# A change to a kernel

A Trainium2 kernel in raw Bass. Each change is traced through the code before it is run; then its result is given, and at the end why.

## The inputs

From the reference program:

~~~python
kernel_name = 'mk_dlrm_tower_d1_rec_r8_26dd7d'
~~~

The reference program's inputs, by name, type and shape:

~~~text
r_dense_features: float32 [512, 128]
ids: int32 [512, 26]
tbl_0: float32 [1250, 128]
tbl_1: float32 [1250, 128]
tbl_2: float32 [12500, 128]
tbl_3: float32 [1000, 128]
tbl_4: float32 [1000, 128]
tbl_5: float32 [1250, 128]
tbl_6: float32 [125000, 128]
tbl_7: float32 [1250, 128]
tbl_8: float32 [1000, 128]
tbl_9: float32 [1250, 128]
tbl_10: float32 [1000, 128]
tbl_11: float32 [1000, 128]
tbl_12: float32 [1250, 128]
tbl_13: float32 [12500, 128]
tbl_14: float32 [1000, 128]
tbl_15: float32 [1250, 128]
tbl_16: float32 [12500, 128]
tbl_17: float32 [1000, 128]
tbl_18: float32 [12500, 128]
tbl_19: float32 [1000, 128]
tbl_20: float32 [1000, 128]
tbl_21: float32 [12500, 128]
tbl_22: float32 [12500, 128]
tbl_23: float32 [12500, 128]
tbl_24: float32 [1000, 128]
tbl_25: float32 [1000, 128]
W_top1: float32 [607, 512]
b_top1: float32 [512]
W_top2: float32 [512, 256]
b_top2: float32 [256]
W_top3: float32 [256, 1]
~~~

## The kernel

This version passes the check below.

~~~python
from contextlib import ExitStack
import numpy as np
import concourse.bass as bass
from concourse import mybir
ALU = mybir.AluOpType
ACT = mybir.ActivationFunctionType
F32 = mybir.dt.float32
F32R = mybir.dt.float32r
BF16 = mybir.dt.bfloat16
I32 = mybir.dt.int32
I16 = mybir.dt.int16
P = 128
B = 512
D = 128
F = 26
N = F + 1
NPAD = 32
RUN = 4
TILES = B // P
BANK = 512
H1, H2 = 512, 256
M1, M2 = H1 // P, H2 // P
ONEHOT_TABLES = [4, 10, 11, 17, 19, 20, 24, 25, 3, 0, 8, 14]
VP = 125
CHUNKS = [8] * 9 + [10] + [8] * 2
CH = max(CHUNKS)
SIZES = sorted(set(CHUNKS))
FIRST_COLUMN = {c: sum(x + 1 for x in SIZES if x < c) for c in SIZES}
ROW_COLUMNS = sum(c + 1 for c in SIZES)
UNITS = [[0], [1, 2], [3, 4], [5, 6], [7, 8], [9], [10, 11]]
UNIT_OF = [u for u, members in enumerate(UNITS) for _ in members]
COMPARED = [CHUNKS[members[0]] - 1 for members in UNITS]
BEFORE_UNIT = [sum(COMPARED[:u]) for u in range(len(UNITS))]
UNIT_RING = 2
IDROW_RING = 3
SLOTS = max(CHUNKS[members[0]] * len(members) for members in UNITS)
assert sum(UNITS, []) == list(range(len(CHUNKS))) and all(len({CHUNKS[h] for h in m}) == 1 for m in UNITS)
LOW_BEFORE = []
_owed = []
for _u, _members in enumerate(UNITS):
    _end = COMPARED[_u]
    _places = {_c: [(h, half) for h in _owed] for half, _c in enumerate((3, 4))}
    for _c, half in ((4 if _u == 1 else _end, 0), (_end, 1)):
        _places[_c] = _places.get(_c, []) + [(_members[0], half)]
    LOW_BEFORE.append(_places)
    _owed = _members[1:]
LOW_AT_END = [(h, half) for h in _owed for half in range(2)]
VP_A = VP // 16 * 16
NOH = len(ONEHOT_TABLES)
TABLE_RING = 4
WORK_RING = 2
ROWS_RING = 2
COLUMNS = [[(0, B)]] * (NOH - 1) + [[(0, P), (P, B)]]
PIECES = NOH + 1
GATHERED = [f for f in range(F) if f not in ONEHOT_TABLES]
SOURCES = [f + 1 for f in GATHERED]
GROUP_SIZES = [4, 4, 3, 3]
GROUP_STARTS = [sum(GROUP_SIZES[:i]) for i in range(len(GROUP_SIZES))]
GROUPS = [(t, SOURCES[i:i + k]) for t in range(TILES) for i, k in zip(GROUP_STARTS, GROUP_SIZES)]
assert sum(GROUP_SIZES) == len(SOURCES)
AFTER_LOOKUP = [[], [], [], [0], [1], [2], [3], [4], [5], [6, 7], [8], []]
IN_GRAM = [9]
IN_GAP = []
BEFORE_GRAM = [[], [], []]
AFTER_LAYER2 = [[10, 11, 12], [13, 14, 15], []]
ORDER = sum(AFTER_LOOKUP, []) + IN_GRAM + IN_GAP
for _t in range(TILES - 1):
    ORDER += BEFORE_GRAM[_t] + AFTER_LAYER2[_t]
assert ORDER == list(range(len(GROUPS)))
GROUPS_UP_TO = [sum(t <= tile for t, _ in GROUPS) for tile in range(TILES)]
WARM_UP = 13
HIGH, LOW = PARTS = range(2)
def rounded(h, half):
    return h + 1 + (half if h == 0 else 1)
TRI = 3
TRIANGLE = []
_at = 0
for _i in range(0, N, TRI):
    TRIANGLE.append((_i, N - 1 - _i, _at))
    _at += TRI * (N - 1 - _i)
ZC = -(-_at // P)
ZUSED = _at
FIRST_COPIES = sum(at < P for _, _, at in TRIANGLE)
FIRST_ROWS = FIRST_COPIES * TRI
BY_VECTOR = len(TRIANGLE) - 2
def runs(features):
    out = []
    for slot, n in enumerate(features):
        if out and out[-1][1] + out[-1][2] == n:
            out[-1][2] += 1
        else:
            out.append([slot, n, 1])
    return out
def packed_w1(w1):
    first_row = [D + sum(N - 1 - a for a in range(i)) for i in range(N)]
    packed = np.zeros((ZC * P, H1), w1.dtype)
    for i, length, at in TRIANGLE:
        for u in range(TRI):
            left = N - 1 - (i + u)
            packed[at + u * length:at + u * length + left] = w1[first_row[i + u]:first_row[i + u] + left]
    chunks = list(packed.reshape(ZC, P, H1)) + [w1[0:D], w1[w1.shape[0] - D:]]
    return np.ascontiguousarray(np.stack(chunks, axis=1))
def build(nc, dense_by_column, ids, ids_by_table, tables, w1, w2, columns, identity, out):
    with ExitStack() as ctx:
        def sb(name, shape, dt):
            return ctx.enter_context(nc.sbuf_tensor(name, shape, dt))
        def sem(name):
            return ctx.enter_context(nc.semaphore(name))
        ident_sb = sb("ident_sb", [P, P], F32)
        row_id = sb("row_id", [P, ROW_COLUMNS], F32)
        distance = sb("distance", [VP, 2, B], F32)
        first_abs = sb("first_abs", [P, 1], F32)
        ident = ident_sb[:, :]
        zeros = sb("zeros", [P, BANK], BF16)
        ids_sb = sb("ids_sb", [P, TILES, F], I32)
        dense_sb = sb("dense_sb", [D, B], F32)
        rows_sb = sb("rows_sb", [P, ROWS_RING, len(GATHERED), D], F32)
        xt = sb("xt", [P, B // RUN, N, RUN], F32)
        table_sb = sb("table_sb", [P, TABLE_RING, CH * D], F32)
        parts_sb = [sb(f"part{i}_sb", [VP, WORK_RING, CH * D], F32R) for i in PARTS]
        idrow = sb("idrow", [P, IDROW_RING, 2, B], I16)
        onehot = sb("onehot", [VP, UNIT_RING, SLOTS, B], F32R)
        zz = table_sb[:, 0, 0:(N + 1) * NPAD].rearrange("p (m n) -> p m n", n=NPAD)
        z = table_sb[:, 1, 0:ZC * P]
        zt = table_sb[:, 1, ZC * P:3 * ZC * P].rearrange("p (t c b) -> p t c b", t=2, c=ZC)
        h1 = table_sb[:, 2, 0:2 * H1].rearrange("p (t m b) -> p t m b", t=2, m=M1)
        h2 = table_sb[:, 3, 0:TILES * H2].rearrange("p (t m b) -> p t m b", t=TILES, m=M2)
        w1_sb = sb("w1_sb", [P, ZC + 2, H1], F32)
        w1d = sb("w1d", [P, H1], F32)
        w2_sb = sb("w2_sb", [P, M1, H2], F32)
        columns_sb = sb("columns_sb", [P, M1 + 2 * M2], F32)
        b1_sb = columns_sb[:, 0:M1]
        b2_sb = columns_sb[:, M1:M1 + M2]
        w3_sb = columns_sb[:, M1 + M2:M1 + 2 * M2]
        y_sb = sb("y_sb", [P, P], F32)
        def bank(name, banks=1):
            return ctx.enter_context(nc.psum_tensor(name, [P, banks, BANK], F32))
        ps_a = bank("ps_a", 2)
        ps_rows = bank("ps_rows", 2)
        ps_gram = bank("ps_gram", 2)
        ps_z = bank("ps_z")
        ps_h2 = bank("ps_h2")
        SPB = NPAD // 2
        ids_landed = sem("ids_landed")
        ident_landed = sem("ident_landed")
        row_id_ready = sem("row_id_ready")
        dense_landed = sem("dense_landed")
        w1_landed = sem("w1_landed")
        layers_landed = sem("layers_landed")
        idrow_landed = [sem(f"idrow_landed{i}") for i in range(IDROW_RING)]
        table_landed = [sem(f"table_landed{i}") for i in range(TABLE_RING)]
        group_landed = [sem(f"group_landed{g}") for g in range(len(GROUPS))]
        zeros_ready = sem("zeros_ready")
        gram_zeroed = sem("gram_zeroed")
        w1d_summed = sem("w1d_summed")
        onehot_ready = sem("onehot_ready")
        last_onehot_ready = sem("last_onehot_ready")
        dense_copied = sem("dense_copied")
        distance_ready = sem("distance_ready")
        part_ready = [sem(f"part{i}_ready") for i in PARTS]
        lookup_done = sem("lookup_done")
        lookup_copied = sem("lookup_copied")
        group_turned = sem("group_turned")
        group_copied = sem("group_copied")
        gram_done = sem("gram_done")
        blocks_turned = sem("blocks_turned")
        first_chunk_packed = sem("first_chunk_packed")
        triangle_packed = sem("triangle_packed")
        z_turned = sem("z_turned")
        z_copied = sem("z_copied")
        h1_done = sem("h1_done")
        h1_low_ready = sem("h1_low_ready")
        h1_high_ready = sem("h1_high_ready")
        h2_done = sem("h2_done")
        h2_ready = sem("h2_ready")
        y_done = sem("y_done")
        y_copied = sem("y_copied")
        stored = sem("stored")
        def unit_onehot(u, c):
            members = UNITS[u]
            chunks = CHUNKS[members[0]]
            slots = onehot[:, u % UNIT_RING, 0:len(members) * chunks, :]
            return slots.rearrange("p (i c) b -> p i c b", c=chunks)[:, :, c, :]
        def diagonal(i, length):
            flat, step = zz[:, :, :].rearrange("p m n -> p (m n)"), NPAD + 1
            first = i * step + 1
            return flat[:, first:first + TRI * step].rearrange("p (r l) -> p r l", r=TRI)[:, :, 0:length]
        def z_bank(t, c):
            return ps_rows[:, 0, :] if t == TILES - 1 and c == 0 else ps_z[:, 0, :]
        def h2_block(t, m):
            return ps_rows[:, 1, 0:P] if t == TILES - 1 and m == M2 - 1 else ps_h2[:, 0, m * P:(m + 1) * P]
        def y_row(t):
            return ps_h2[NPAD * t:NPAD * t + 1, 0, H2:H2 + P]
        def load_ids(queue, u):
            first, n = UNITS[u][0], len(UNITS[u])
            queue.dma_start(idrow[:, u % IDROW_RING, 0:n, :], ids_by_table[:, first:first + n, :]) \
                 .then_inc(idrow_landed[u % IDROW_RING], 16)
        def load_first_table(queue, a, b):
            n = CHUNKS[0] * D
            rows = tables[ONEHOT_TABLES[0]].rearrange("(p c) d -> p (c d)", c=CHUNKS[0])
            queue.dma_start(table_sb[a:b, 0, 0:n], rows[a:b, :]).then_inc(table_landed[0], 16)
        block = ctx.enter_context(nc.Block())
        @block.sync
        def _(sp):
            def load_table(h):
                s, f = h % TABLE_RING, ONEHOT_TABLES[h]
                u = UNIT_OF[h]
                if h == UNITS[u][0]:
                    if u >= IDROW_RING:
                        sp.wait_ge(onehot_ready, BEFORE_UNIT[u - IDROW_RING] + COMPARED[u - IDROW_RING])
                        sp.wait_ge(distance_ready, u - IDROW_RING + 1)
                    load_ids(sp, u)
                if h >= TABLE_RING:
                    sp.wait_ge(part_ready[LOW], 2 * (h - TABLE_RING + 1))
                n = CHUNKS[h] * D
                rows = tables[f].rearrange("(p c) d -> p (c d)", c=CHUNKS[h])
                sp.dma_start(table_sb[0:VP_A, s, 0:n], rows[0:VP_A, :]).then_inc(table_landed[s], 16)
                sp.dma_start(table_sb[VP_A:VP, s, 0:n], rows[VP_A:VP, :]).then_inc(table_landed[s], 16)
            sp.dma_start(ids_sb[:, :, :], ids).then_inc(ids_landed, 16)
            load_first_table(sp, 0, VP_A)
            sp.wait_ge(idrow_landed[0], 16)
            for h in range(1, TABLE_RING):
                load_table(h)
            sp.dma_start(dense_sb[:, :], dense_by_column).then_inc(dense_landed, 16)
            sp.dma_start(ident_sb[:, :], identity).then_inc(ident_landed, 16)
            for h in range(TABLE_RING, NOH):
                load_table(h)
            sp.dma_start(w1_sb[:, :, :], w1).then_inc(w1_landed, 16)
            sp.dma_start(w2_sb[:, :, :], w2).then_inc(layers_landed, 16)
            sp.dma_start(columns_sb[:, :], columns).then_inc(layers_landed, 16)
            sp.wait_ge(y_copied, TILES)
            sp.dma_start(out.rearrange("(t p) o -> t (o p)", p=P), y_sb[0:P:NPAD, :]).then_inc(stored, 16)
            sp.wait_ge(stored, 16)
        @block.gpsimd
        def _(pool):
            for c in SIZES:
                first = FIRST_COLUMN[c]
                pool.iota(row_id[:, first:first + c], [[1, c]], base=0, channel_multiplier=c,
                          allow_small_or_imprecise_dtypes=True).then_inc(row_id_ready, 1)
                pool.iota(row_id[:, first + c:first + c + 1], [[1, 1]], base=1 - c, channel_multiplier=-c,
                          allow_small_or_imprecise_dtypes=True).then_inc(row_id_ready, 1)
            pool.wait_ge(ids_landed, 16)
            for g, (t, features) in enumerate(GROUPS):
                if t >= ROWS_RING and t != GROUPS[g - 1][0]:
                    pool.wait_ge(group_turned, GROUPS_UP_TO[t - ROWS_RING])
                for n in features:
                    f = n - 1
                    pool.indirect_dma_start(
                        rows_sb[:, t % ROWS_RING, GATHERED.index(f), :], None, tables[f],
                        bass.IndirectOffsetOnAxis(ids_sb[:, t, f:f + 1], 0),
                    ).then_inc(group_landed[g], 16)
        @block.tensor
        def _(pe):
            def lookup(h, piece=0):
                w, chunks, u = h % WORK_RING, CHUNKS[h], UNIT_OF[h]
                member = h - UNITS[u][0]
                a, b = COLUMNS[h][piece]
                if h + piece >= 2:
                    pe.wait_ge(lookup_copied, h + piece - 1)
                for half in range(2):
                    for part in PARTS:
                        if part == HIGH:
                            pe.wait_ge(part_ready[HIGH], rounded(h, half))
                        else:
                            pe.wait_ge(part_ready[LOW], 2 * h + 1 + half)
                        for c in range(half * chunks // 2, (half + 1) * chunks // 2):
                            if part == HIGH and c < chunks - 1:
                                pe.wait_ge(onehot_ready, BEFORE_UNIT[u] + c + 1)
                            elif part == HIGH:
                                pe.wait_ge(last_onehot_ready, u + 1)
                            last = pe.matmul(ps_a[:, (h + piece) % 2, a:b], parts_sb[part][:, w, c * D:(c + 1) * D],
                                             unit_onehot(u, c)[:, member, a:b], start=(part == HIGH and c == 0),
                                             stop=(part == LOW and c == chunks - 1))
                last.then_inc(lookup_done, 1)
            def turn_group(g):
                t, features = GROUPS[g]
                if g >= 2:
                    pe.wait_ge(group_copied, g - 1)
                if g == 0:
                    pe.wait_ge(ident_landed, 16)
                pe.wait_ge(group_landed[g], 16 * len(features))
                for slot, n in enumerate(features):
                    last = pe.transpose(ps_rows[:, g % 2, slot * P:(slot + 1) * P],
                                        rows_sb[:, t % ROWS_RING, GATHERED.index(n - 1), :], ident)
                last.then_inc(group_turned, 1)
            def gram(t, half):
                if half == 0:
                    pe.wait_ge(group_copied, GROUPS_UP_TO[t])
                    pe.wait_ge(lookup_copied, PIECES if t else NOH)
                    if t == 0:
                        pe.wait_ge(dense_copied, 1)
                        pe.wait_ge(gram_zeroed, 1)
                    else:
                        pe.wait_ge(blocks_turned, t)
                for s in range(SPB):
                    for j in range(P // NPAD):
                        b = t * P + j * NPAD + half * SPB + s
                        x = xt[:, b // RUN, :, b % RUN]
                        last = pe.matmul(ps_gram[j * NPAD:j * NPAD + N, half, s * N:(s + 1) * N], x, x,
                                         start=True, stop=True)
                if half == 1:
                    last.then_inc(gram_done, 1)
            def turn_z(t, chunks):
                if t < TILES - 1:
                    pe.wait_ge(triangle_packed, t + 1)
                elif 0 in chunks:
                    pe.wait_ge(first_chunk_packed, 1)
                else:
                    pe.wait_ge(triangle_packed, t + 2)
                if t:
                    pe.wait_ge(z_copied, t)
                for c in chunks:
                    last = pe.transpose(z_bank(t, c)[:, c * P:(c + 1) * P], z[:, c * P:(c + 1) * P], ident)
                last.then_inc(z_turned, 1)
            def layer1_dense(t, k):
                if t == 0 and k == 0:
                    pe.wait_ge(w1d_summed, 1)
                    pe.wait_ge(lookup_copied, PIECES)
                elif t:
                    pe.wait_ge(h1_high_ready if k else h1_low_ready, t)
                for m in range(2 * k, 2 * k + 2):
                    pe.matmul(ps_a[:, m // 2, (m % 2) * P:(m % 2 + 1) * P], w1d[:, m * P:(m + 1) * P],
                              dense_sb[:, t * P:(t + 1) * P], start=(m % 2 == 0), stop=False, skip_group_check=True)
            def layer1_pairs(t, k, chunks=range(ZC)):
                if k == 0:
                    if t == 0:
                        pe.wait_ge(w1_landed, 16)
                    pe.wait_ge(z_copied, t + 1 + (t == TILES - 1 and ZC - 1 in chunks))
                for m in range(2 * k, 2 * k + 2):
                    for c in chunks:
                        last = pe.matmul(ps_a[:, k, (m % 2) * P:(m % 2 + 1) * P], w1_sb[:, c, m * P:(m + 1) * P],
                                         zt[:, t % 2, c, :], start=False, stop=(c == ZC - 1), skip_group_check=True)
                if ZC - 1 in chunks:
                    last.then_inc(h1_done, 1)
            def layer2(t, half):
                if half == 0:
                    pe.wait_ge(layers_landed, 32)
                    if t:
                        pe.wait_ge(h2_ready, M2 * t)
                    pe.wait_ge(h1_low_ready, t + 1)
                for k in range(1, M1) if half else range(1):
                    if k == M1 // 2:
                        pe.wait_ge(h1_high_ready, t + 1)
                    for m in range(M2):
                        last = pe.matmul(ps_h2[:, 0, m * P:(m + 1) * P], w2_sb[:, k, m * P:(m + 1) * P], h1[:, t % 2, k, :],
                                         start=(k == 0 and m == 0), stop=(k == M1 - 1), skip_group_check=True)
                if half:
                    last.then_inc(h2_done, 1)
            def layer2_last():
                t = TILES - 1
                pe.wait_ge(y_copied, t)
                for half, ready in enumerate((h1_low_ready, h1_high_ready)):
                    pe.wait_ge(ready, t + 1)
                    for m in range(M2):
                        for k in range(half * M1 // 2, (half + 1) * M1 // 2):
                            last = pe.matmul(h2_block(t, m), w2_sb[:, k, m * P:(m + 1) * P], h1[:, t % 2, k, :],
                                             start=(k == 0), stop=(k == M1 - 1))
                        if half:
                            last.then_inc(h2_done, 1)
            def layer3(tiles):
                for k in range(M2):
                    if tiles[-1] == TILES - 1:
                        pe.wait_ge(h2_ready, M2 * (TILES - 1) + k + 1)
                    elif k == 0:
                        pe.wait_ge(h2_ready, M2 * (tiles[-1] + 1))
                    for t in tiles:
                        last = pe.matmul(y_row(t), w3_sb[:, k:k + 1], h2[:, t, k, :],
                                         start=(k == 0), stop=(k == M2 - 1))
                last.then_inc(y_done, 1)
            pe.wait_ge(zeros_ready, 1)
            for _ in range(WARM_UP):
                pe.matmul(ps_z[:, 0, :], zeros[:, 0:P], zeros[:, :], start=True, stop=True)
            for h in range(NOH):
                lookup(h)
                for g in AFTER_LOOKUP[h]:
                    turn_group(g)
            gram(0, 0)
            for g in IN_GRAM:
                turn_group(g)
            gram(0, 1)
            lookup(NOH - 1, 1)
            for g in IN_GAP:
                turn_group(g)
            turn_z(0, range(ZC))
            for k in range(2):
                layer1_dense(0, k)
            for t in range(TILES - 1):
                layer1_pairs(t, 0)
                for g in BEFORE_GRAM[t]:
                    turn_group(g)
                gram(t + 1, 0)
                layer1_pairs(t, 1)
                gram(t + 1, 1)
                for half in range(2):
                    layer2(t, half)
                for g in AFTER_LAYER2[t]:
                    turn_group(g)
                if t < TILES - 2:
                    layer1_dense(t + 1, 0)
                    turn_z(t + 1, range(ZC))
                    layer1_dense(t + 1, 1)
            t = TILES - 1
            for k in range(2):
                layer1_dense(t, k)
            turn_z(t, range(1))
            layer3(range(TILES - 1))
            layer1_pairs(t, 0, range(1))
            turn_z(t, range(1, ZC))
            layer1_pairs(t, 1, range(1))
            layer1_pairs(t, 0, range(1, ZC))
            layer1_pairs(t, 1, range(1, ZC))
            layer2_last()
            layer3([t])
        @block.vector
        def _(dve):
            dve.memset(zeros[:, :], 0.0).then_inc(zeros_ready, 1)
            dve.memset(ps_gram[:, :, 0:SPB * N], 0.0).then_inc(gram_zeroed, 1)
            dve.wait_ge(row_id_ready, 2 * len(SIZES))
            def compare(u):
                members, w = UNITS[u], u % IDROW_RING
                n = len(members)
                dve.wait_ge(idrow_landed[w], 16 * (u // IDROW_RING + 1))
                if u >= UNIT_RING:
                    dve.wait_ge(lookup_done, UNITS[u - UNIT_RING][-1] + 1)
                first = FIRST_COLUMN[CHUNKS[members[0]]]
                for c in range(COMPARED[u]):
                    for h, half in LOW_BEFORE[u].get(c, []):
                        make_low(h, half)
                    dve.tensor_scalar(unit_onehot(u, c), idrow[0:VP, w, 0:n, :],
                                      row_id[0:VP, first + c:first + c + 1], None, ALU.is_equal).then_inc(onehot_ready, 1)
                for h, half in LOW_BEFORE[u].get(COMPARED[u], []):
                    make_low(h, half)
            def make_low(h, half):
                s, w, middle = h % TABLE_RING, h % WORK_RING, CHUNKS[h] // 2 * D
                columns = slice(middle, CHUNKS[h] * D) if half else slice(0, middle)
                dve.wait_ge(part_ready[HIGH], rounded(h, half))
                dve.tensor_tensor(parts_sb[LOW][:, w, columns], table_sb[0:VP, s, columns],
                                  parts_sb[HIGH][:, w, columns].bitcast(F32), ALU.subtract).then_inc(part_ready[LOW], 1)
            for u in range(len(UNITS)):
                compare(u)
            for h, half in LOW_AT_END:
                make_low(h, half)
            dve.wait_ge(part_ready[LOW], 2 * NOH)
            dve.memset(z[:, ZUSED:], 0.0)
            dve.wait_ge(w1_landed, 16)
            dve.tensor_tensor(w1d[:, :], w1_sb[:, ZC, :], w1_sb[:, ZC + 1, :], ALU.add).then_inc(w1d_summed, 1)
            for t in range(TILES):
                dve.wait_ge(gram_done, t + 1)
                if t:
                    dve.wait_ge(triangle_packed, t)
                blocks = ps_gram[:, :, 0:SPB * N].rearrange("p k (s m) -> p m k s", m=N)
                if t < TILES - 1:
                    dve.transpose(zz[:, 0:N, :], blocks).then_inc(blocks_turned, 1)
                    dve.wait_ge(blocks_turned, t + 1)
                else:
                    dve.transpose(zz[:, 0:FIRST_ROWS, :], blocks[:, 0:FIRST_ROWS]).then_inc(blocks_turned, 1)
                    dve.transpose(zz[:, FIRST_ROWS:N, :], blocks[:, FIRST_ROWS:N]).then_inc(blocks_turned, 1)
                    dve.wait_ge(blocks_turned, t + 2)
                if t:
                    dve.wait_ge(z_turned, t)
                for i, length, at in TRIANGLE if t < TILES - 1 else TRIANGLE[FIRST_COPIES:BY_VECTOR]:
                    last = dve.tensor_copy(
                        z[:, at:at + TRI * length].rearrange("p (r l) -> p r l", r=TRI),
                        diagonal(i, length))
                last.then_inc(triangle_packed, 1)
                dve.wait_ge(h1_done, 2 * (t + 1))
                if t == 0:
                    dve.wait_ge(layers_landed, 32)
                if t >= 2:
                    dve.wait_ge(h2_done, t - 1)
                for m in range(M1 // 2, M1):
                    last = dve.tensor_scalar(h1[:, t % 2, m, :], ps_a[:, 1, (m % 2) * P:(m % 2 + 1) * P],
                                             b1_sb[:, m:m + 1], 0.0, ALU.add, ALU.max)
                last.then_inc(h1_high_ready, 1)
        @block.scalar
        def _(act):
            def round_table(h):
                s, w = h % TABLE_RING, h % WORK_RING
                act.wait_ge(table_landed[s], 32 * (h // TABLE_RING + 1))
                if h >= WORK_RING:
                    act.wait_ge(lookup_done, h - WORK_RING + 1)
                n = CHUNKS[h] * D
                for first, end in ((0, n // 2), (n // 2, n)) if h == 0 else ((0, n),):
                    act.copy(parts_sb[HIGH][:, w, first:end], table_sb[0:VP, s, first:end]).then_inc(part_ready[HIGH], 1)
            def last_onehot(u):
                members, w = UNITS[u], u % IDROW_RING
                n, chunks = len(members), CHUNKS[members[0]]
                negated = FIRST_COLUMN[chunks] + chunks
                act.wait_ge(idrow_landed[w], 16 * (u // IDROW_RING + 1))
                if u:
                    act.wait_ge(last_onehot_ready, u)
                act.activation(distance[:, 0:n, :], idrow[0:VP, w, 0:n, :], ACT.Abs, bias=row_id[0:VP, negated:negated + 1]) \
                   .then_inc(distance_ready, 1)
                if u >= UNIT_RING:
                    act.wait_ge(lookup_done, UNITS[u - UNIT_RING][-1] + 1)
                act.wait_ge(distance_ready, u + 1)
                act.activation(unit_onehot(u, chunks - 1), distance[:, 0:n, :], ACT.Relu, bias=1.0, scale=-1.0) \
                   .then_inc(last_onehot_ready, 1)
            def copy_lookup(h, piece=0):
                act.wait_ge(lookup_done, h + piece + 1)
                a, b = COLUMNS[h][piece]
                act.copy(xt[:, a // RUN:b // RUN, ONEHOT_TABLES[h] + 1, :],
                         ps_a[:, (h + piece) % 2, a:b].rearrange("p (q r) -> p q r", r=RUN)).then_inc(lookup_copied, 1)
            def copy_group(g):
                t, features = GROUPS[g]
                act.wait_ge(group_turned, g + 1)
                for slot, n, count in runs(features):
                    last = act.copy(
                        xt[:, t * P // RUN:(t + 1) * P // RUN, n:n + count, :].rearrange("p q n r -> p n q r"),
                        ps_rows[:, g % 2, slot * P:(slot + count) * P].rearrange("p (n q r) -> p n q r", n=count, r=RUN))
                last.then_inc(group_copied, 1)
            def pack_triangle(copies, turned, packed):
                act.wait_ge(blocks_turned, turned)
                act.wait_ge(z_turned, TILES - 1)
                for i, length, at in copies:
                    last = act.copy(z[:, at:at + TRI * length].rearrange("p (r l) -> p r l", r=TRI),
                                    diagonal(i, length))
                last.then_inc(packed, 1)
            def copy_z(t, chunks=range(ZC)):
                first, count = chunks[0], len(chunks)
                act.wait_ge(z_turned, t + 1 + (first > 0))
                if t >= 2:
                    act.wait_ge(h1_done, 2 * (t - 1))
                act.copy(zt[:, t % 2, first:first + count, :],
                         z_bank(t, first)[:, first * P:(first + count) * P].rearrange("p (c b) -> p c b", c=count)) \
                   .then_inc(z_copied, 1)
            def relu1_low(t):
                act.wait_ge(h1_done, 2 * t + 1)
                if t == 0:
                    act.wait_ge(layers_landed, 32)
                if t >= 2:
                    act.wait_ge(h2_done, t - 1)
                for m in range(M1 // 2):
                    last = act.activation(h1[:, t % 2, m, :], ps_a[:, 0, m * P:(m + 1) * P], ACT.Relu, bias=b1_sb[:, m:m + 1])
                last.then_inc(h1_low_ready, 1)
            def relu2(t):
                for m in range(M2):
                    act.wait_ge(h2_done, t + 1 + (m if t == TILES - 1 else 0))
                    act.activation(h2[:, t, m, :], h2_block(t, m), ACT.Relu, bias=b2_sb[:, m:m + 1]) \
                       .then_inc(h2_ready, 1)
            def copy_y(t):
                act.wait_ge(y_done, 2 if t == TILES - 1 else 1)
                act.copy(y_sb[NPAD * t:NPAD * t + 1, :], y_row(t)).then_inc(y_copied, 1)
            load_ids(act, 0)
            load_first_table(act, VP_A, VP)
            act.wait_ge(zeros_ready, 1)
            act.activation(first_abs[:, :], zeros[:, 0:1], ACT.Abs)
            act.wait_ge(row_id_ready, 2 * len(SIZES))
            last_onehot(0)
            for h in range(WORK_RING):
                round_table(h)
            last_onehot(1)
            for h in range(NOH):
                copy_lookup(h)
                if h + WORK_RING < NOH:
                    round_table(h + WORK_RING)
                u = UNIT_OF[h]
                if h == UNITS[u][-1] and u + UNIT_RING < len(UNITS):
                    last_onehot(u + UNIT_RING)
                if h == WORK_RING:
                    act.wait_ge(dense_landed, 16)
                    act.copy(xt[:, :, 0, :], dense_sb[:, :].rearrange("p (q r) -> p q r", r=RUN)).then_inc(dense_copied, 1)
                for g in AFTER_LOOKUP[h]:
                    copy_group(g)
            for g in IN_GRAM:
                copy_group(g)
            copy_lookup(NOH - 1, 1)
            for g in IN_GAP:
                copy_group(g)
            copy_z(0)
            for t in range(TILES - 1):
                relu1_low(t)
                for g in BEFORE_GRAM[t]:
                    copy_group(g)
                relu2(t)
                for g in AFTER_LAYER2[t]:
                    copy_group(g)
                if t < TILES - 2:
                    copy_z(t + 1)
            pack_triangle(TRIANGLE[:FIRST_COPIES], TILES, first_chunk_packed)
            copy_z(t + 1, range(1))
            pack_triangle(TRIANGLE[BY_VECTOR:], TILES + 1, triangle_packed)
            copy_z(t + 1, range(1, ZC))
            for t in range(TILES - 1):
                copy_y(t)
            t = TILES - 1
            relu1_low(t)
            relu2(t)
            copy_y(t)
_INPUTS = [f"tbl_{f}" for f in range(F)]
def kernel(**inputs):
    import concourse.bacc as bacc
    from concourse.bass_utils import run_bass_kernel_spmd
    nc = bacc.Bacc("TRN2", target_bir_lowering=False, num_devices=1)
    arrays = {name: np.ascontiguousarray(inputs[name]) for name in _INPUTS}
    arrays["dense_by_column"] = np.ascontiguousarray(np.asarray(inputs["r_dense_features"]).T)
    ids = np.asarray(inputs["ids"])
    by_table = ids.T[ONEHOT_TABLES].astype(np.int16)
    arrays["ids_by_table"] = np.ascontiguousarray(np.broadcast_to(by_table[None, :, :], (P, NOH, B)))
    arrays["ids"] = np.ascontiguousarray(ids.reshape(TILES, P, F).transpose(1, 0, 2))
    arrays["w1"] = packed_w1(np.asarray(inputs["W_top1"]))
    arrays["w2"] = np.ascontiguousarray(np.asarray(inputs["W_top2"]).reshape(M1, P, H2).transpose(1, 0, 2))
    b1, b2, w3 = (np.asarray(inputs[name]) for name in ("b_top1", "b_top2", "W_top3"))
    arrays["columns"] = np.ascontiguousarray(
        np.concatenate([b1.reshape(M1, P).T, b2.reshape(M2, P).T, w3.reshape(M2, P).T], axis=1))
    arrays["identity"] = np.eye(P, dtype=np.float32)
    a = {name: nc.dram_tensor(name, x.shape, mybir.dt.from_np(x.dtype), kind="ExternalInput").ap()
         for name, x in arrays.items()}
    out = nc.dram_tensor("y", (B, 1), F32, kind="ExternalOutput").ap()
    build(nc, a["dense_by_column"], a["ids"], a["ids_by_table"], [a[f"tbl_{f}"] for f in range(F)],
          a["w1"], a["w2"], a["columns"], a["identity"], out)
    result = run_bass_kernel_spmd(nc, [arrays], core_ids=[0])
    return result.results[0]["y"]
~~~

## The check

Each version is built for the chip and then run in the instruction-level simulator with its race detector on. The run must end, and the outputs must be finite and agree with the reference within bounds. A version can fail by a data race, a semaphore race, a deadlock, NaN or inf, wrong values, a read of memory that it has not written, or a refusal by the build. The simulator fills memory that was never written with NaN and refuses most reads of bytes that still belong to an earlier tile.

## Change 1, to the kernel above

~~~diff
--- before.py
+++ after.py
@@ -61,13 +61,13 @@
 AFTER_LOOKUP = [[], [], [], [0], [1], [2], [3], [4], [5], [6, 7], [8], []]
 IN_GRAM = [9]
 IN_GAP = []
-BEFORE_GRAM = [[], [], []]
-AFTER_LAYER2 = [[10, 11, 12], [13, 14, 15], []]
-ORDER = sum(AFTER_LOOKUP, []) + IN_GRAM + IN_GAP
-for _t in range(TILES - 1):
-    ORDER += BEFORE_GRAM[_t] + AFTER_LAYER2[_t]
+BEFORE_LAYER1 = [10, 11]
+AFTER_LAYER2 = [12, 13, 14, 15]
+ORDER = sum(AFTER_LOOKUP, []) + IN_GRAM + IN_GAP + BEFORE_LAYER1 + AFTER_LAYER2
 assert ORDER == list(range(len(GROUPS)))
 GROUPS_UP_TO = [sum(t <= tile for t, _ in GROUPS) for tile in range(TILES)]
+PAIRS = TILES // 2
+WIDE = 2 * P
 WARM_UP = 13
 HIGH, LOW = PARTS = range(2)
 def rounded(h, half):
@@ -80,9 +80,6 @@
     _at += TRI * (N - 1 - _i)
 ZC = -(-_at // P)
 ZUSED = _at
-FIRST_COPIES = sum(at < P for _, _, at in TRIANGLE)
-FIRST_ROWS = FIRST_COPIES * TRI
-BY_VECTOR = len(TRIANGLE) - 2
 def runs(features):
     out = []
     for slot, n in enumerate(features):
@@ -122,9 +119,10 @@
         onehot = sb("onehot", [VP, UNIT_RING, SLOTS, B], F32R)
         zz = table_sb[:, 0, 0:(N + 1) * NPAD].rearrange("p (m n) -> p m n", n=NPAD)
         z = table_sb[:, 1, 0:ZC * P]
-        zt = table_sb[:, 1, ZC * P:3 * ZC * P].rearrange("p (t c b) -> p t c b", t=2, c=ZC)
-        h1 = table_sb[:, 2, 0:2 * H1].rearrange("p (t m b) -> p t m b", t=2, m=M1)
+        h1 = table_sb[:, 2, 0:M1 * WIDE].rearrange("p (m b) -> p m b", m=M1)
         h2 = table_sb[:, 3, 0:TILES * H2].rearrange("p (t m b) -> p t m b", t=TILES, m=M2)
+        zt_last = sb("zt_last", [P, ZC, 2, P], F32)
+        zt = [table_sb[:, 1, ZC * P:3 * ZC * P].rearrange("p (c t b) -> p c t b", c=ZC, t=2), zt_last[:, :, :, :]]
         w1_sb = sb("w1_sb", [P, ZC + 2, H1], F32)
         w1d = sb("w1d", [P, H1], F32)
         w2_sb = sb("w2_sb", [P, M1, H2], F32)
@@ -185,12 +183,8 @@
             flat, step = zz[:, :, :].rearrange("p m n -> p (m n)"), NPAD + 1
             first = i * step + 1
             return flat[:, first:first + TRI * step].rearrange("p (r l) -> p r l", r=TRI)[:, :, 0:length]
-        def z_bank(t, c):
-            return ps_rows[:, 0, :] if t == TILES - 1 and c == 0 else ps_z[:, 0, :]
-        def h2_block(t, m):
-            return ps_rows[:, 1, 0:P] if t == TILES - 1 and m == M2 - 1 else ps_h2[:, 0, m * P:(m + 1) * P]
         def y_row(t):
-            return ps_h2[NPAD * t:NPAD * t + 1, 0, H2:H2 + P]
+            return ps_rows[NPAD * t:NPAD * t + 1, 1, 0:P]
         def load_ids(queue, u):
             first, n = UNITS[u][0], len(UNITS[u])
             queue.dma_start(idrow[:, u % IDROW_RING, 0:n, :], ids_by_table[:, first:first + n, :]) \
@@ -300,70 +294,49 @@
                                          start=True, stop=True)
                 if half == 1:
                     last.then_inc(gram_done, 1)
-            def turn_z(t, chunks):
-                if t < TILES - 1:
-                    pe.wait_ge(triangle_packed, t + 1)
-                elif 0 in chunks:
-                    pe.wait_ge(first_chunk_packed, 1)
-                else:
-                    pe.wait_ge(triangle_packed, t + 2)
+            def turn_z(t):
+                pe.wait_ge(triangle_packed, t + 1)
                 if t:
                     pe.wait_ge(z_copied, t)
-                for c in chunks:
-                    last = pe.transpose(z_bank(t, c)[:, c * P:(c + 1) * P], z[:, c * P:(c + 1) * P], ident)
+                for c in range(ZC):
+                    last = pe.transpose(ps_z[:, 0, c * P:(c + 1) * P], z[:, c * P:(c + 1) * P], ident)
                 last.then_inc(z_turned, 1)
-            def layer1_dense(t, k):
-                if t == 0 and k == 0:
+            def layer1_dense(p):
+                if p == 0:
                     pe.wait_ge(w1d_summed, 1)
                     pe.wait_ge(lookup_copied, PIECES)
-                elif t:
-                    pe.wait_ge(h1_high_ready if k else h1_low_ready, t)
+                for m in range(M1):
+                    if p and m % 2 == 0:
+                        pe.wait_ge(h1_high_ready if m else h1_low_ready, p)
+                    pe.matmul(ps_a[:, m // 2, (m % 2) * WIDE:(m % 2 + 1) * WIDE], w1d[:, m * P:(m + 1) * P],
+                              dense_sb[:, p * WIDE:(p + 1) * WIDE], start=(m % 2 == 0), stop=False, skip_group_check=True)
+            def layer1_pairs(p, k):
+                if k == 0:
+                    if p == 0:
+                        pe.wait_ge(w1_landed, 16)
+                    pe.wait_ge(z_copied, 2 * p + 2)
                 for m in range(2 * k, 2 * k + 2):
-                    pe.matmul(ps_a[:, m // 2, (m % 2) * P:(m % 2 + 1) * P], w1d[:, m * P:(m + 1) * P],
-                              dense_sb[:, t * P:(t + 1) * P], start=(m % 2 == 0), stop=False, skip_group_check=True)
-            def layer1_pairs(t, k, chunks=range(ZC)):
-                if k == 0:
-                    if t == 0:
-                        pe.wait_ge(w1_landed, 16)
-                    pe.wait_ge(z_copied, t + 1 + (t == TILES - 1 and ZC - 1 in chunks))
-                for m in range(2 * k, 2 * k + 2):
-                    for c in chunks:
-                        last = pe.matmul(ps_a[:, k, (m % 2) * P:(m % 2 + 1) * P], w1_sb[:, c, m * P:(m + 1) * P],
-                                         zt[:, t % 2, c, :], start=False, stop=(c == ZC - 1), skip_group_check=True)
-                if ZC - 1 in chunks:
-                    last.then_inc(h1_done, 1)
-            def layer2(t, half):
-                if half == 0:
-                    pe.wait_ge(layers_landed, 32)
-                    if t:
-                        pe.wait_ge(h2_ready, M2 * t)
-                    pe.wait_ge(h1_low_ready, t + 1)
-                for k in range(1, M1) if half else range(1):
-                    if k == M1 // 2:
-                        pe.wait_ge(h1_high_ready, t + 1)
-                    for m in range(M2):
-                        last = pe.matmul(ps_h2[:, 0, m * P:(m + 1) * P], w2_sb[:, k, m * P:(m + 1) * P], h1[:, t % 2, k, :],
-                                         start=(k == 0 and m == 0), stop=(k == M1 - 1), skip_group_check=True)
-                if half:
-                    last.then_inc(h2_done, 1)
-            def layer2_last():
-                t = TILES - 1
-                pe.wait_ge(y_copied, t)
+                    for c in range(ZC):
+                        last = pe.matmul(ps_a[:, k, (m % 2) * WIDE:(m % 2 + 1) * WIDE], w1_sb[:, c, m * P:(m + 1) * P],
+                                         zt[p][:, c, :, :].rearrange("p t b -> p (t b)"),
+                                         start=False, stop=(c == ZC - 1), skip_group_check=True)
+                last.then_inc(h1_done, 1)
+            def layer2(p):
+                pe.wait_ge(layers_landed, 32)
+                if p:
+                    pe.wait_ge(h2_ready, M2 * p)
                 for half, ready in enumerate((h1_low_ready, h1_high_ready)):
-                    pe.wait_ge(ready, t + 1)
+                    pe.wait_ge(ready, p + 1)
                     for m in range(M2):
                         for k in range(half * M1 // 2, (half + 1) * M1 // 2):
-                            last = pe.matmul(h2_block(t, m), w2_sb[:, k, m * P:(m + 1) * P], h1[:, t % 2, k, :],
-                                             start=(k == 0), stop=(k == M1 - 1))
+                            last = pe.matmul(ps_h2[:, 0, m * WIDE:(m + 1) * WIDE], w2_sb[:, k, m * P:(m + 1) * P], h1[:, k, :],
+                                             start=(k == 0 and m == 0), stop=(k == M1 - 1), skip_group_check=True)
                         if half:
                             last.then_inc(h2_done, 1)
-            def layer3(tiles):
+            def layer3(p):
                 for k in range(M2):
-                    if tiles[-1] == TILES - 1:
-                        pe.wait_ge(h2_ready, M2 * (TILES - 1) + k + 1)
-                    elif k == 0:
-                        pe.wait_ge(h2_ready, M2 * (tiles[-1] + 1))
-                    for t in tiles:
+                    pe.wait_ge(h2_ready, M2 * p + k + 1)
+                    for t in (2 * p, 2 * p + 1):
                         last = pe.matmul(y_row(t), w3_sb[:, k:k + 1], h2[:, t, k, :],
                                          start=(k == 0), stop=(k == M2 - 1))
                 last.then_inc(y_done, 1)
@@ -381,36 +354,29 @@
             lookup(NOH - 1, 1)
             for g in IN_GAP:
                 turn_group(g)
-            turn_z(0, range(ZC))
+            for half in range(2):
+                gram(1, half)
+            turn_z(0)
+            layer1_dense(0)
+            turn_z(1)
+            for g in BEFORE_LAYER1:
+                turn_group(g)
             for k in range(2):
-                layer1_dense(0, k)
-            for t in range(TILES - 1):
-                layer1_pairs(t, 0)
-                for g in BEFORE_GRAM[t]:
-                    turn_group(g)
-                gram(t + 1, 0)
-                layer1_pairs(t, 1)
-                gram(t + 1, 1)
-                for half in range(2):
-                    layer2(t, half)
-                for g in AFTER_LAYER2[t]:
-                    turn_group(g)
-                if t < TILES - 2:
-                    layer1_dense(t + 1, 0)
-                    turn_z(t + 1, range(ZC))
-                    layer1_dense(t + 1, 1)
-            t = TILES - 1
+                layer1_pairs(0, k)
+                gram(2, k)
+            layer2(0)
+            for g in AFTER_LAYER2:
+                turn_group(g)
+            for half in range(2):
+                gram(3, half)
+            turn_z(2)
+            layer1_dense(1)
+            layer3(0)
+            turn_z(3)
             for k in range(2):
-                layer1_dense(t, k)
-            turn_z(t, range(1))
-            layer3(range(TILES - 1))
-            layer1_pairs(t, 0, range(1))
-            turn_z(t, range(1, ZC))
-            layer1_pairs(t, 1, range(1))
-            layer1_pairs(t, 0, range(1, ZC))
-            layer1_pairs(t, 1, range(1, ZC))
-            layer2_last()
-            layer3([t])
+                layer1_pairs(1, k)
+            layer2(1)
+            layer3(1)
         @block.vector
         def _(dve):
             dve.memset(zeros[:, :], 0.0).then_inc(zeros_ready, 1)
@@ -444,34 +410,34 @@
             dve.memset(z[:, ZUSED:], 0.0)
             dve.wait_ge(w1_landed, 16)
             dve.tensor_tensor(w1d[:, :], w1_sb[:, ZC, :], w1_sb[:, ZC + 1, :], ALU.add).then_inc(w1d_summed, 1)
-            for t in range(TILES):
+            def pack(t):
                 dve.wait_ge(gram_done, t + 1)
                 if t:
                     dve.wait_ge(triangle_packed, t)
                 blocks = ps_gram[:, :, 0:SPB * N].rearrange("p k (s m) -> p m k s", m=N)
-                if t < TILES - 1:
-                    dve.transpose(zz[:, 0:N, :], blocks).then_inc(blocks_turned, 1)
-                    dve.wait_ge(blocks_turned, t + 1)
-                else:
-                    dve.transpose(zz[:, 0:FIRST_ROWS, :], blocks[:, 0:FIRST_ROWS]).then_inc(blocks_turned, 1)
-                    dve.transpose(zz[:, FIRST_ROWS:N, :], blocks[:, FIRST_ROWS:N]).then_inc(blocks_turned, 1)
-                    dve.wait_ge(blocks_turned, t + 2)
+                dve.transpose(zz[:, 0:N, :], blocks).then_inc(blocks_turned, 1)
+                dve.wait_ge(blocks_turned, t + 1)
                 if t:
                     dve.wait_ge(z_turned, t)
-                for i, length, at in TRIANGLE if t < TILES - 1 else TRIANGLE[FIRST_COPIES:BY_VECTOR]:
+                for i, length, at in TRIANGLE:
                     last = dve.tensor_copy(
                         z[:, at:at + TRI * length].rearrange("p (r l) -> p r l", r=TRI),
                         diagonal(i, length))
                 last.then_inc(triangle_packed, 1)
-                dve.wait_ge(h1_done, 2 * (t + 1))
-                if t == 0:
+            def relu1_high(p):
+                dve.wait_ge(h1_done, 2 * (p + 1))
+                if p == 0:
                     dve.wait_ge(layers_landed, 32)
-                if t >= 2:
-                    dve.wait_ge(h2_done, t - 1)
+                else:
+                    dve.wait_ge(h2_done, M2 * p)
                 for m in range(M1 // 2, M1):
-                    last = dve.tensor_scalar(h1[:, t % 2, m, :], ps_a[:, 1, (m % 2) * P:(m % 2 + 1) * P],
+                    last = dve.tensor_scalar(h1[:, m, :], ps_a[:, 1, (m % 2) * WIDE:(m % 2 + 1) * WIDE],
                                              b1_sb[:, m:m + 1], 0.0, ALU.add, ALU.max)
                 last.then_inc(h1_high_ready, 1)
+            for p in range(PAIRS):
+                pack(2 * p)
+                pack(2 * p + 1)
+                relu1_high(p)
         @block.scalar
         def _(act):
             def round_table(h):
@@ -509,37 +475,27 @@
                         xt[:, t * P // RUN:(t + 1) * P // RUN, n:n + count, :].rearrange("p q n r -> p n q r"),
                         ps_rows[:, g % 2, slot * P:(slot + count) * P].rearrange("p (n q r) -> p n q r", n=count, r=RUN))
                 last.then_inc(group_copied, 1)
-            def pack_triangle(copies, turned, packed):
-                act.wait_ge(blocks_turned, turned)
-                act.wait_ge(z_turned, TILES - 1)
-                for i, length, at in copies:
-                    last = act.copy(z[:, at:at + TRI * length].rearrange("p (r l) -> p r l", r=TRI),
-                                    diagonal(i, length))
-                last.then_inc(packed, 1)
-            def copy_z(t, chunks=range(ZC)):
-                first, count = chunks[0], len(chunks)
-                act.wait_ge(z_turned, t + 1 + (first > 0))
-                if t >= 2:
-                    act.wait_ge(h1_done, 2 * (t - 1))
-                act.copy(zt[:, t % 2, first:first + count, :],
-                         z_bank(t, first)[:, first * P:(first + count) * P].rearrange("p (c b) -> p c b", c=count)) \
-                   .then_inc(z_copied, 1)
-            def relu1_low(t):
-                act.wait_ge(h1_done, 2 * t + 1)
-                if t == 0:
+            def copy_z(t):
+                act.wait_ge(z_turned, t + 1)
+                act.copy(zt[t // 2][:, :, t % 2, :],
+                         ps_z[:, 0, 0:ZC * P].rearrange("p (c b) -> p c b", c=ZC)).then_inc(z_copied, 1)
+            def relu1_low(p):
+                act.wait_ge(h1_done, 2 * p + 1)
+                if p == 0:
                     act.wait_ge(layers_landed, 32)
-                if t >= 2:
-                    act.wait_ge(h2_done, t - 1)
+                else:
+                    act.wait_ge(h2_done, M2 * p)
                 for m in range(M1 // 2):
-                    last = act.activation(h1[:, t % 2, m, :], ps_a[:, 0, m * P:(m + 1) * P], ACT.Relu, bias=b1_sb[:, m:m + 1])
+                    last = act.activation(h1[:, m, :], ps_a[:, 0, m * WIDE:(m + 1) * WIDE], ACT.Relu, bias=b1_sb[:, m:m + 1])
                 last.then_inc(h1_low_ready, 1)
-            def relu2(t):
+            def relu2(p):
                 for m in range(M2):
-                    act.wait_ge(h2_done, t + 1 + (m if t == TILES - 1 else 0))
-                    act.activation(h2[:, t, m, :], h2_block(t, m), ACT.Relu, bias=b2_sb[:, m:m + 1]) \
-                       .then_inc(h2_ready, 1)
+                    act.wait_ge(h2_done, M2 * p + m + 1)
+                    act.activation(h2[:, 2 * p:2 * p + 2, m, :],
+                                   ps_h2[:, 0, m * WIDE:(m + 1) * WIDE].rearrange("p (t b) -> p t b", t=2),
+                                   ACT.Relu, bias=b2_sb[:, m:m + 1]).then_inc(h2_ready, 1)
             def copy_y(t):
-                act.wait_ge(y_done, 2 if t == TILES - 1 else 1)
+                act.wait_ge(y_done, t // 2 + 1)
                 act.copy(y_sb[NPAD * t:NPAD * t + 1, :], y_row(t)).then_inc(y_copied, 1)
             load_ids(act, 0)
             load_first_table(act, VP_A, VP)
@@ -568,25 +524,21 @@
             for g in IN_GAP:
                 copy_group(g)
             copy_z(0)
-            for t in range(TILES - 1):
-                relu1_low(t)
-                for g in BEFORE_GRAM[t]:
-                    copy_group(g)
-                relu2(t)
-                for g in AFTER_LAYER2[t]:
-                    copy_group(g)
-                if t < TILES - 2:
-                    copy_z(t + 1)
-            pack_triangle(TRIANGLE[:FIRST_COPIES], TILES, first_chunk_packed)
-            copy_z(t + 1, range(1))
-            pack_triangle(TRIANGLE[BY_VECTOR:], TILES + 1, triangle_packed)
-            copy_z(t + 1, range(1, ZC))
-            for t in range(TILES - 1):
-                copy_y(t)
-            t = TILES - 1
-            relu1_low(t)
-            relu2(t)
-            copy_y(t)
+            copy_z(1)
+            for g in BEFORE_LAYER1:
+                copy_group(g)
+            relu1_low(0)
+            relu2(0)
+            for g in AFTER_LAYER2:
+                copy_group(g)
+            copy_z(2)
+            copy_y(0)
+            copy_y(1)
+            copy_z(3)
+            relu1_low(1)
+            relu2(1)
+            copy_y(2)
+            copy_y(3)
 _INPUTS = [f"tbl_{f}" for f in range(F)]
 def kernel(**inputs):
     import concourse.bacc as bacc
~~~

### Trace

1. The hunks, in order.
- Schedule lists: groups 10 and 11 move before layer 1 and 12..15 follow layer 2. `PAIRS = 2` and `WIDE = 256` are new.
- `FIRST_COPIES`, `FIRST_ROWS` and `BY_VECTOR` are removed.
- Views: `h1` becomes one buffer `[P, 4, 256]`. `zt` becomes a list of a table view and the new SBUF tensor `zt_last`.
- `z_bank` and `h2_block` are removed. `y_row` moves from `ps_h2` to `ps_rows` bank 1.
- PE functions: `turn_z` goes by whole tile, and `layer1_dense`, `layer1_pairs`, `layer2` and `layer3` go by pair of tiles.
- PE order is rewritten. DVE gets `pack(t)` and `relu1_high(p)`. ACT loses `pack_triangle`, and `copy_z`, `relu1_low`, `relu2` and `copy_y` get new thresholds and order.

2. Space. The triangle lengths 26, 23, 20, 17, 14, 11, 8, 5, 2 sum to 126, times 3 is 378, so `ZC = 3`. `zt_last` takes 3*2*128*4 = 3072 B.
The other tensors: 512 + 80 + 4096 + 4 + 1024 + 416 + 2048 + 14336 + 55296 + 20480 + 20480 + 6144 + 65536 + 10240 + 2048 + 4096 + 32 + 512 = 207380 B. The new total is 210452 B. The Trainium skill's SBUF page gives about 208 KiB usable, 212992 B. About 2.5 KB remain, more than small alignment padding takes.
PSUM stays at 2+2+2+1+1 = 8 banks.

3. Views inside the table slots of 1280 elements. `zt[0]` covers 384..1151, `h1` 0..1023, `h2` 0..1023. All fit. Could the first `copy_z` overwrite table 9 in slot 1? It waits `z_turned >= 1`, which follows `triangle_packed >= 1`, which follows DVE's `wait_ge(part_ready[LOW], 2 * NOH)`. Closed. Merging `p t b -> p (t b)` in `zt[p][:, c]` is contiguous, 256 elements, because the layout is c, t, b.

4. Gram and triangle. `gram(1, 0)` now comes before `turn_z(0)`. It waits `group_copied >= 8`, `lookup_copied >= 13`, `blocks_turned >= 1`. ACT reaches `copy_lookup(11, 1)` without needing `z_turned`, and DVE's `pack(0)` turns blocks after `gram_done >= 1`. No cycle.
`pack(1)` waits `gram_done >= 2`, `triangle_packed >= 1` before overwriting `zz`, and `z_turned >= 1` before overwriting `z`. `turn_z(1)` waits `triangle_packed >= 2` and `z_copied >= 1`, so `ps_z` has been emptied. Tiles 2 and 3 repeat this with 3 and 4.

5. Groups. `turn_group(10)` waits `group_copied >= 9`; ACT has copied group 9 before `copy_z(0)`. ACT then does `copy_z(0)`, `copy_z(1)`, groups 10 and 11, matching PE's `turn_z(0)`, `turn_z(1)`, 10, 11. Tile 2's gathers wait `group_turned >= 4`, tile 3's wait 8, both already reachable. `gram(2, 0)` waits `group_copied >= 12` and `blocks_turned >= 2`; both come without anything after it on PE. `gram(3, 0)` waits 16 and 3; `pack(2)` follows `relu1_high(0)`, which needs `h1_done >= 2`, given by `layer1_pairs(0, 1)`.

6. Layer 1 accumulation. In bank `m // 2`, m even has `start=True` at columns 0..255 and m odd has `start=False` at 256..511. Does m odd add to stale lookup data? The PSUM page says a starting matmul clears the bits of the whole 2 KiB bank in its quadrants, so m odd overwrites. The pairs then add. `relu1_low(0)` reads bank 0 after `h1_done >= 1`, when PE is on `ps_gram` and `ps_a` bank 1. `relu1_high(0)` reads bank 1 after 2. `layer1_dense(1)` waits `h1_low_ready >= 1` for bank 0 and `h1_high_ready >= 1` for bank 1. Closed, including by bank.

7. `h1` is a single buffer. Pair 1's writers wait `h2_done >= M2 * p` = 2, given by the last matmul of `layer2(0)`. Matmuls complete in order, so all reads are over.

8. Layer 2, with real numbers. `ps_h2` is one bank of 512 fp32. Block m=0 is columns 0..255, block m=1 is 256..511.
Half 0: m=0 k=0 (start), k=1; m=1 k=0 (no start, bits clear, overwrite), k=1. Half 1: m=0 k=2, k=3, then `last.then_inc(h2_done, 1)` brings it to 1; then m=1 k=2, k=3, and the increment brings it to 2.
ACT in `relu2(0)`, m=0: `act.wait_ge(h2_done, M2 * p + m + 1)` = 1, then `act.activation(h2[:, 0:2, 0, :], ps_h2[:, 0, 0:256] ...)`.
Is anything ordering that read against PE's two matmuls for m=1, k=2 and 3? PE has no wait between them and the increment: `ready` was taken before the m loop. ACT waits only for 1. They are unordered.
The bytes differ (0..255 against 256..511), but the bank and all four quadrants are the same. The Trainium skill's PSUM page says a TensorE write and a ScalarE read in one bank × quadrant raise `PSUM_COLLISION` even at disjoint columns, and that guarding goes by bank, not address.

9. Could the overlap be only nominal? After the increment PE still has two fp32 matmuls of 256 columns, each at least 256 array cycles. ACT is past `relu1_low(0)` and idle at this wait, so its 256-element reads start while they run. `relu2(1)` repeats this at `h2_done >= 3`.
The removed `h2_block` put the last tile's m=1 block in `ps_rows` bank 1, and the earlier tiles had only one `h2_done` increment, after both blocks. The separation that the early increment needed is gone.

10. Remaining places. `layer3(0)` writes `ps_rows` bank 1, last used by group 15; PE passed `group_copied >= 16` in `gram(3, 0)`. `copy_y(0)` and `copy_y(1)` wait `y_done >= 1`. `layer3(1)` waits `h2_ready >= 3`, which ACT gives after both copies in its queue, and it writes partitions 64 and 96, other quadrants. `copy_y(2)` and `copy_y(3)` wait 2. `layer2(1)` waits `h2_ready >= 2` before reusing `ps_h2`. ACT's `copy_y(0)` precedes `copy_z(3)`, and PE's `layer3(0)` precedes `turn_z(3)`: no cycle. The store waits `y_copied >= 4`.

11. Weighing. Values, deadlock, space and unwritten reads all close. One fault stands: ScalarE reads `ps_h2` columns 0..255 while TensorE writes columns 256..511 of the same bank and quadrants, with no semaphore between them, in both pairs. It first arises in `layer2(0)` against `relu2(0)`. The forecast is a PSUM bank conflict, counted as a data race.

Verdict before the run: it fails with a data race (chance of passing: 9 in 100).

### Result

The version failed with a data race.

~~~text
PsumBankConflict: PSUM bank conflict (core 0): Activation READ(ps_h2) and the earlier PE WRITE(ps_h2) both use PSUM bank 7, partitions 0-31, and nothing orders them: the earlier instruction is PE instruction #681 and engine Activation is only synchronized with PE instructions through #679.
Prior Instruction I-1179 :  PE Matmult out=[dt.float32@ps_h2_set+256:[[512, 128], [1, 256]]] in=[dt.float32@table_sb_set+3328:[[5120, 128], [1, 256]], dt.float32@w2_sb_set+896:[[1024, 128], [1, 128]]] start_tensor_calc=False stop_tensor_calc=True tile_size=(128, 128) tile_position=(0, 0)  update:S[h2_done]++1
Current Instruction I-1722 : ACT Activation wait:S[h2_done]>=1 out=[dt.float32@table_sb_set+3840:[[5120, 128], [256, 2], [1, 128]]] in=[dt.float32@ps_h2_set:[[512, 128], [1, 256]], dt.float32@columns_sb_set+4:[[8, 128], [1, 1]], 1, 0] func=ActivationFunctionType.Relu  update:S[h2_ready]++1
~~~

## Trying a fix

Step 8 found this fault. Activation's read of `ps_h2` waits `h2_done>=1`, which covers PE through #679; PE #681 still writes from column 256 of bank 7. `relu2` must wait for both blocks' increments, and its formula serves both pairs.

~~~diff
--- before.py
+++ after.py
@@ -491,5 +491,5 @@
             def relu2(p):
                 for m in range(M2):
-                    act.wait_ge(h2_done, M2 * p + m + 1)
+                    act.wait_ge(h2_done, M2 * (p + 1))
                     act.activation(h2[:, 2 * p:2 * p + 2, m, :],
                                    ps_h2[:, 0, m * WIDE:(m + 1) * WIDE].rearrange("p (t b) -> p t b", t=2),
~~~

The wait becomes 2 for pair 0 and 4 for pair 1, so both blocks are complete before ScalarE reads either. `layer2(0)` needs nothing from `relu2(0)`, and `layer2(1)` still waits `h2_ready >= 2`, so no cycle arises and the later reuse stays ordered. Space and values are unchanged. The remaining risk is a second fault in the reordered tail, though the handoffs of `ps_rows`, `ps_z`, `h1` and `z` recount cleanly. Chance of passing: 91 in 100.

The patched version passed the check.

The run confirms that the patched version passes the simulator check; it was not run on a chip. The patch cures the fault: the wait of `M2 * (p + 1)` puts both blocks' writes before either read. It gives up only the overlap of the first `relu2` read with the last matmuls of block `m` = 1. A separate bank for one block would keep that overlap, but needs ordering against the bank's other users.

## Why change 1 failed

The deciding rule is in the Trainium skill's PSUM page: engines are kept apart by bank × quadrant, so disjoint columns of one bank give no protection. Before the change, tiles 0 to 2 raised `h2_done` once, after both blocks, and the last tile had its blocks in two banks.

A chip would be harmed if the accesses overlap, which is likely here (not run): that page gives error 1004 and mostly wrong reads.

The trace in hindsight. The forecast was right, and step 8 decided it; the passing run bears that out, since only the wait that step 8 named was changed. The space sum in step 2 recounts to 207380 and 210452 B.

The first result also shows that the build accepted the kernel's space and operands, since the message comes from a run. The patched version keeps the tile-pair order, so the absence of deadlock in steps 4, 5 and 10 holds in it too. Step 9's timing on silicon is not run.

To carry over. When a change keeps two PSUM blocks in one bank and signals each block separately, check whether each read of the first is ordered against every TensorE write of the second, either before it or after it, by bank × quadrant rather than by columns.
